# A change to a kernel

A Trainium2 kernel in raw Bass. Each change is traced through the code before it is run; then its result is given, and at the end why.

## The inputs

From the reference program:

~~~python
kernel_name = 'mk_metaformer_d1_conv_nchw96_f94f06'
~~~

The reference program's inputs, by name, type and shape:

~~~text
x: float32 [2, 96, 256, 256]
L0_conv_norm1_w: float32 [96]
L0_conv_norm1_b: float32 [96]
L0_conv_wq: float32 [96, 64]
L0_conv_wk: float32 [96, 64]
L0_conv_wv: float32 [96, 96]
L0_conv_wproj: float32 [96, 96]
L0_conv_norm2_w: float32 [96]
L0_conv_norm2_b: float32 [96]
L0_conv_fc1_w: float32 [96, 192]
L0_conv_fc1_b: float32 [192]
L0_conv_dw_w: float32 [192, 1, 5, 5]
L0_conv_dw_b: float32 [192]
L0_conv_fc2_w: float32 [192, 96]
L0_conv_fc2_b: float32 [96]
L0_ffn_W1: float32 [384, 96]
L0_ffn_b1: float32 [384]
L0_ffn_W2: float32 [96, 384]
L0_ffn_b2: float32 [96]
~~~

## The kernel

This version passes the check below. Parts that the changes do not touch are left out, as marked.

~~~python
import concourse.bass as bass
from concourse import mybir
from contextlib import ExitStack
import numpy as np
B, C, H, W = 2, 96, 256, 256
HEADS, DQ, DV = 4, 16, 24
MLP, FFN = 192, 384
PATCH, STEP = 16, 14
NPOS = 19
LAST = NPOS - 1
PULL = LAST * STEP - (H - PATCH)
NSTRIP = B * NPOS
TOK = PATCH * W
PT = PATCH * PATCH
HP = H + 4
NCH = 16
CW = TOK // NCH
fp32, bf16, fp16, fp8 = mybir.dt.float32, mybir.dt.bfloat16, mybir.dt.float16, mybir.dt.float8e5
ALU, ACT, AX = mybir.AluOpType, mybir.ActivationFunctionType, mybir.AxisListType
def hold(eng, passed, signal, count):
    eng.wait_ge(signal, count)
    eng.sem_inc(passed, 1)
def norm_stage(nc, x, ident, stat_sel, bcast_sel, xhat, rnorm, nblk=B * H * W // TOK):
    ctx = ExitStack()
    with ctx:
        def sb(name, shape, dt=fp32):
            return ctx.enter_context(nc.sbuf_tensor(name, shape, dt))
        def sem(name):
            return ctx.enter_context(nc.semaphore(name))
        X = [sb(f"X{i}", [C, TOK]) for i in range(2)]
        XH = [sb(f"XH{i}", [C, TOK]) for i in range(2)]
        SQ = sb("SQ", [C, 4, 2 * CW])
        STD = sb("STD", [C, CW])
        VR = sb("VR", [C, CW])
        RCP = sb("RCP", [C, 2, CW])
        RES = sb("RES", [C, 2, CW])
        PART = sb("PART", [C, CW], bf16)
        RB = sb("RB", [C, CW], bf16)
        EPS = sb("EPS", [C, 2])
        SSEL = sb("SSEL", [C, NCH, C])
        MEANW = sb("MEANW", [C, C])
        BSEL32 = sb("BSEL32", [C, NCH, C])
        BSEL = sb("BSEL", [C, NCH, C], bf16)
        P = ctx.enter_context(nc.psum_tensor("P0", [128, 8, 512], fp32))
# ... lines 45 to 51 left out
        VSTEPS = 7
        BPI = H * W // TOK
        pair = lambda j: slice(j * 2 * CW, (j + 1) * 2 * CW)
# ... lines 55 to 65 left out
            def where(i):
                b = sp.snap(i // BPI)
                return b, nc.s_assert_within(sp.snap(i - b * BPI), 0, BPI - 1, **in_image)
# ... lines 69 to 92 left out
        def pipeline(eng, front, back):
            front(0, 0, None)
            with eng.Fori(0, nblk // 2 - 1) as k:
                i = eng.snap(k * 2)
                front(1, i + 1, k)
                back(0, i)
                front(0, i + 2, k + 1)
                back(1, i + 1)
            front(1, nblk - 1, nblk // 2 - 1)
            back(0, nblk - 2)
            back(1, nblk - 1)
        @block.tensor
        def _(pe):
            T = nc.tensor
            pe.wait_ge(w_loaded, 48)
            pe.wait_ge(dve_init, 1)
            def front(par, i, k):
                pe.wait_ge(x_loaded[par], 16 if k is None else k * 16 + 16)
                def mean(j):
                    T.matmul(P[0:C, j % 4, :], MEANW[:, :], X[par][:, pair(j)], start=True, stop=True).then_inc(pe_mean, 1)
                for j in range(4):
                    mean(j)
# ... lines 115 to 123 left out
            def back(par, i):
                pe.wait_ge(dve_parts, i + 1)
                for j in range(8):
                    if j >= 2:
                        pe.wait_ge(dve_xh, i * 8 + (j - 1))
                    for c in (2 * j, 2 * j + 1):
                        m = T.matmul(P[0:C, 6 + j % 2, (c % 2) * CW:(c % 2 + 1) * CW], BSEL[:, c, :], RB[:, :], start=True, stop=True)
                    m.then_inc(pe_bc, 1)
            pipeline(pe, front, back)
        @block.scalar
        def _(act):
            A = nc.scalar
            act.wait_ge(dve_init, 1)
            def front(par, i, k):
                for j in range(8):
                    act.wait_ge(dve_cen, i * 8 + (j + 1))
                    if j >= 4:
                        act.wait_ge(pe_var, i * 8 + (j - 3))
                    A.activation(SQ[:, j % 4, :], XH[par][:, pair(j)], ACT.Square).then_inc(act_sq, 1)
                act.wait_ge(pe_var, i * 8 + 8)
                A.activation(STD[:, :], P[0:C, 4 + par, 0:CW], ACT.Sqrt, bias=EPS[:, 0:1]).then_inc(act_std, 1)
                act.wait_ge(dve_step, i * VSTEPS + 3)
                A.activation(STD[:, :], VR[:, :], ACT.Sqrt, bias=EPS[:, 1:2]).then_inc(act_std, 1)
            pipeline(act, front, lambda par, i: None)
        @block.vector
        def _(dve):
            V = nc.vector
# ... lines 151 to 154 left out
            def centre(par, i):
                for j in range(8):
                    dve.wait_ge(pe_mean, i * 8 + (j + 1))
                    V.tensor_tensor(XH[par][:, pair(j)], X[par][:, pair(j)], P[0:C, j % 4, :], ALU.subtract).then_inc(dve_cen, 1)
            def chain(par, i):
                v0 = i * VSTEPS
                steps = [0]
                def small(ins):
                    steps[0] += 1
                    ins.then_inc(dve_step, 1)
                    dve.wait_ge(dve_step, v0 + steps[0])
# ... lines 166 to 181 left out
            def back(par, i):
                for j in range(8):
                    dve.wait_ge(pe_bc, i * 8 + (j + 1))
                    V.tensor_tensor(XH[par][:, pair(j)], XH[par][:, pair(j)], P[0:C, 6 + j % 2, :], ALU.mult).then_inc(dve_xh, 1)
            centre(0, 0)
            chain(0, 0)
# ... lines 188 to 202 left out
QK_STEP = {2: 0, 3: 2, 4: 4, 5: 6, 6: 8, 7: 10, 0: 15, 1: 17}
OUT_STEP = {4: 1, 5: 3, 6: 5, 7: 7, 0: 12, 1: 14, 2: 16, 3: 18}
GROUPS = ((0, 5), (5, 10), (10, 15), (15, NPOS))
GROUP_STEP = (6, 11, 16, 1)
NCK = 8
CKC = W // NCK
CK = CKC * PATCH
def attention_stage(nc, xhat, rnorm, n1w, n1b, wq, wk, wv, wproj, ident, share, qrows, sums, x2map, nstrip=NSTRIP):
    ctx = ExitStack()
    with ctx:
        def sb(name, shape, dt=fp32):
            return ctx.enter_context(nc.sbuf_tensor(name, shape, dt))
        def sem(name):
            return ctx.enter_context(nc.semaphore(name))
        XH = sb("XHS", [C, 2, PATCH, W])
        RN = sb("RNS", [C, PATCH, W])
        Y = sb("Y", [C + 1, W, PATCH])
        QS = sb("QS", [128, TOK])
        KS = sb("KS", [128, TOK])
        QB = sb("QB", [128, TOK], bf16)
        KB = sb("KB", [128, TOK], bf16)
        ACCO = sb("ACCO", [128, W, PATCH])
        OS = sb("OS", [128, NPOS, PT])
        RB = sb("RBC", [128, 2, 5, PT])
        RS = sb("RSC", [128, 2, 5 * 8])
        SH = sb("SH", [128, NPOS * 8])
        TOP = sb("TOP", [128, 5 * STEP * STEP])
        TOP0 = sb("TOPA", [128, 2 * STEP])
        EDGE = sb("EDGE", [128, 5 * 2 * PATCH])
        EDGE0 = sb("EDGEA", [128, STEP * PATCH])
        WQKV = sb("WQKV", [C + 1, 2 * 128])
        RAW = sb("RAW", [C, 2 * 128])
        NW = sb("NW", [C, 2])
        WP = sb("WP", [128, C])
        IDN = sb("IDN", [128, 128])
        MSK = sb("MSK", [128, 1])
        QF = sb("QF", [128, PT])
        V = sb("V", [128, 2, 2, 128])
        NM = sb("NM", [128, 2, 128])
        PROB = sb("PROB", [128, 2, 4, 2 * PT])
        P = ctx.enter_context(nc.psum_tensor("P1", [128, 8, 512], fp32))
        B_S, B_ST, B_O, B_MV, B_CK = (0, 1, 2, 0), (3, 4), 5, 6, 7
        (w_loaded, x_loaded, rn_loaded, sh_loaded, stored) = (sem(n) for n in (
            "w_loaded", "x_loaded", "rn_loaded", "sh_loaded", "stored"))
        (sums_in, recip_out, rb_loaded, sp_passed) = (sem(n) for n in ("sums_in", "recip_out", "rb_loaded", "sp_passed"))
        ks_loaded = [sem(f"ks_loaded{i}") for i in range(4)]
        (dve_init, dve_w, dve_step, dve_qf, dve_max, dve_qb, dve_kb, dve_rs, dve_rsh, dve_out) = (sem(n) for n in (
            "dve_init", "dve_w", "dve_step", "dve_qf", "dve_max", "dve_qb", "dve_kb", "dve_rs", "dve_rsh", "dve_out"))
        (pe_bias, pe_qk, pe_v, pe_s, pe_mt, pe_st, pe_pv, pe_out) = (sem(n) for n in (
            "pe_bias", "pe_qk", "pe_v", "pe_s", "pe_mt", "pe_st", "pe_pv", "pe_out"))
        (act_qs, act_exp, act_os, act_v) = (sem(n) for n in ("act_qs", "act_exp", "act_os", "act_v"))
        (pool_y, pool_step, pool_grp, pool_passed) = (sem(n) for n in ("pool_y", "pool_step", "pool_grp", "pool_passed"))
        W_LOADS = 5 + 3 + HEADS
        PADS = 32
        NWINS = nstrip * NPOS
        assert nstrip % 2 == 0
        left = lambda j: min(j * STEP, W - PATCH)
        win = lambda j, a=0, b=PT: slice(left(j) * PATCH + a, left(j) * PATCH + b)
        ck = lambda c: slice(c * CK, (c + 1) * CK)
        last_win = lambda c: max(j for j in range(NPOS) if left(j) < (c + 1) * CKC)
        first_new = lambda j: (left(j) + PATCH - 1) // CKC
        heads = lambda t, o: t[:, o:o + 128].rearrange("c (h d) -> c h d", h=HEADS)
        in_image = dict(skip_runtime_bounds_check_because="windows and strips lie in the image by their shapes")
        def counter(eng, k):
            if k is None:
                return lambda s, per, off: s * per + off
            base = {}
            def count(s, per, off):
                if per not in base:
                    base[per] = eng.snap(k * (2 * per))
                return base[per] + (s * per + off)
            return count
        def strips(eng, body):
            body(0, counter(eng, None), None, False, True)
            with eng.Fori(0, nstrip // 2 - 1) as k:
                n = counter(eng, k)
                body(1, n, k, True, True)
                body(2, n, k, True, True)
            body(nstrip - 1, counter(eng, None), None, True, False)
        block = ctx.enter_context(nc.Block())
        @block.sync
        def _(sp):
            def load(dst, src):
                sp.dma_start(dst, src).then_inc(w_loaded, 16)
# ... lines 287 to 307 left out
            def place(s, k):
                if k is None:
                    return s // NPOS, s % NPOS, min(s % NPOS * STEP, H - PATCH)
                u = sp.snap(k * 2 + s)
                b = sp.snap(u // NPOS)
                i = nc.s_assert_within(sp.snap(u - b * NPOS), 0, LAST, **in_image)
                return b, i, nc.s_assert_within(sp.snap(i * STEP - (i // LAST) * PULL), 0, H - PATCH, **in_image)
            def keys(s, n, c):
                hold(sp, sp_passed, act_qs, n(s, NCK, c + 1))
                for h in range(HEADS):
                    sp.dma_start(KS[32 * h:32 * h + DQ, ck(c)], QS[32 * h + DQ:32 * h + 2 * DQ, ck(c)]).then_inc(ks_loaded[c % 4], 16)
            def spread(s, n, q, first):
                j0, j1 = GROUPS[q]
# ... lines 321 to 328 left out
                hold(sp, sp_passed, dve_rsh, n(s, 4, q + 1))
                sp.dma_start(sums[sl, 0:HEADS * PT * nw].rearrange("(p e) -> p e", p=128), RS[:, sl, 0:8 * nw]).then_inc(recip_out, 16)
                hold(sp, sp_passed, recip_out, n(s, 64, 16 * q + 16))
                for h in range(HEADS):
                    sp.dma_start(RB[32 * h:32 * h + 32, sl, 0:nw, :].rearrange("p j t -> p (j t)"),
                                 sums[sl:sl + 1, h * PT * nw:(h + 1) * PT * nw].to_broadcast([32, PT * nw])).then_inc(rb_loaded, 16)
            def store(s, k, side):
                b, i, r = place(s, k)
                half = slice(side * (W // 2), (side + 1) * (W // 2))
                src = XH[:, s % 2, :, half]
                if k is None:
                    dst = x2rows[:, b, 2 + r:2 + r + PATCH, half]
                else:
                    dst = x2rows[:, bass.ds(b, 1), bass.ds(nc.s_assert_within(sp.snap(r + 2), 2, H - PATCH + 2, **in_image), PATCH), half]\
                        .rearrange("c a r w -> c (a r) w")
                sp.dma_start(dst, src).then_inc(stored, 16)
            def fetch(s, k, side):
                b, i, r = next_place(s, k)
                half = slice(side * (W // 2), (side + 1) * (W // 2))
                if k is None:
                    src = xhat[:, b, r * W:r * W + TOK].rearrange("c (r w) -> c r w", w=W)
                else:
                    tok = bass.ds(nc.s_assert_within(sp.snap(r * W), 0, (H - PATCH) * W, **in_image), TOK)
                    src = xhat[:, bass.ds(b, 1), tok].rearrange("c a (r w) -> (c a) r w", w=W)
                sp.dma_start(XH[:, (s + 1) % 2, :, half], src[:, :, half]).then_inc(x_loaded, 16)
            def next_place(s, k):
                return place(s + 1, k)
            def body(s, n, k, prev, follow):
                keys(s, n, 2)
                if prev:
                    spread(s - 1, n, 3, False)
                    b, i, r = place(s, k)
                    sp.dma_start(SH[:, :], share[i, :, :] if k is None else share[bass.ds(i, 1), :, :].rearrange("a p e -> (a p) e"))\
                      .then_inc(sh_loaded, 16)
                if follow:
                    b, i, r = next_place(s, k)
                    hold(sp, sp_passed, pool_y, n(s, NCK, NCK))
                    src = rnorm[b:b + 1, r * W:r * W + TOK] if k is None else \
                        rnorm[bass.ds(b, 1), bass.ds(nc.s_assert_within(sp.snap(r * W), 0, (H - PATCH) * W, **in_image), TOK)]
                    sp.dma_start(flat(RN[:, :, :]), src.to_broadcast([C, TOK])).then_inc(rn_loaded, 16)
                keys(s, n, 3)
                keys(s, n, 4)
                spread(s, n, 0, not prev)
                keys(s, n, 5)
                hold(sp, sp_passed, stored, n(s, 32, PADS - 16 if prev else PADS))
                if prev:
                    hold(sp, sp_passed, dve_out, n(s, NCK, 0))
                    store(s - 1, k, 1)
                if follow:
                    fetch(s, k, 0)
                keys(s, n, 6)
                hold(sp, sp_passed, stored, n(s, 32, PADS))
                if follow:
                    fetch(s, k, 1)
                keys(s, n, 7)
                spread(s, n, 1, not prev)
                if follow:
                    keys(s + 1, n, 0)
                spread(s, n, 2, False)
                if follow:
                    keys(s + 1, n, 1)
                hold(sp, sp_passed, dve_out, n(s, NCK, 4))
                store(s, k, 0)
# ... lines 392 to 402 left out
        def _(pool):
            G = nc.gpsimd
            def fresh_y(s, n, c, first):
                x = slice(c * CKC, (c + 1) * CKC)
                if c == 0:
                    hold(pool, pool_passed, x_loaded, n(s, 32, 32))
                    hold(pool, pool_passed, rn_loaded, n(s, 16, 16))
                if not first:
                    hold(pool, pool_passed, pe_v, n(s - 1, NPOS, last_win(c) + 1))
                G.tensor_tensor(Y[0:C, x, :], XH[:, s % 2, :, x].rearrange("c r w -> c w r"), RN[:, :, x].rearrange("c r w -> c w r"),
                                ALU.mult).then_inc(pool_y, 1)
            split = lambda t, m: t.rearrange("p (x r) -> p x r", r=m)
            o_all = OS[:, :, :].rearrange("p j (x r) -> p j x r", r=PATCH)
            r_all = [RB[:, i, :, :].rearrange("p j (x r) -> p j x r", r=PATCH) for i in range(2)]
            def group(s, n, q, kind, step, prev):
                j0, j1 = GROUPS[q]
                jm = min(j1, LAST)
# ... lines 420 to 444 left out
                def put(ins):
                    done[0] += 1
                    ins.then_inc(pool_step, 1)
                def settle():
                    hold(pool, pool_passed, pool_step, step + done[0])
# ... lines 450 to 470 left out
                return done[0]
            def body(s, n, kind, kind_before, step, prev, follow):
                if prev:
                    step += group(s - 1, n, 3, kind_before, step, s > 1)
                step += group(s, n, 0, kind, step, prev)
                step += group(s, n, 1, kind, step, prev)
                if follow:
                    for c in range(4):
                        fresh_y(s + 1, n, c, False)
                step += group(s, n, 2, kind, step, prev)
                if follow:
                    for c in range(4, NCK):
                        fresh_y(s + 1, n, c, False)
                return step
            KINDS = [0 if i == 0 else 2 if i == LAST else 1 for i in range(NPOS)]
            STEPS_MID = (2 + 6) + (1 + 6) + (1 + 3) + (1 + 3)
# ... lines 487 to 512 left out
        def _(pe):
            T = nc.tensor
            pe.wait_ge(w_loaded, 16 * W_LOADS)
            T.matmul(P[C:C + 1, B_CK, 0:2 * 128], NW[:, 1:2], RAW[:, :], start=True, stop=True).then_inc(pe_bias, 1)
            pe.wait_ge(dve_w, 1)
            yf = Y[:, :, :].rearrange("c x r -> c (x r)")
            af = ACCO[:, :, :].rearrange("p x r -> p (x r)")
            def queries_keys(s, n, c, outs):
                pe.wait_ge(pool_y, n(s, NCK, c + 1))
                if c > 0 or s > 0:
                    pe.wait_ge(act_qs, n(s, NCK, c))
                if outs is not None:
                    pe.wait_ge(dve_out, outs)
                T.matmul(P[:, B_CK, :], WQKV[:, 0:128], yf[:, ck(c)], start=True, stop=True).then_inc(pe_qk, 1)
            def project(s, n, c, kept, outs):
                pe.wait_ge(pool_grp, n(s, 4, c // 2 + 1))
                pe.wait_ge(act_qs, kept)
                if outs is not None:
                    pe.wait_ge(dve_out, outs)
                T.matmul(P[0:C, B_CK, :], WP[:, :], af[:, ck(c)], start=True, stop=True).then_inc(pe_out, 1)
            def values(j):
                for half in range(2):
                    v = T.matmul(P[:, B_MV, PT + half * 128:PT + half * 128 + 128], yf[:, win(j, half * 128, half * 128 + 128)],
                                 WQKV[:, 128:256], start=True, stop=True)
                v.then_inc(pe_v, 1)
            def scores(j, *hs):
                for half in range(2):
                    for h in hs:
                        hr = slice(32 * h, 32 * h + 32)
                        m = T.matmul(P[:, B_S[h], half * PT:(half + 1) * PT],
                                     QB[hr, win(j, half * 128, half * 128 + 128)], KB[hr, win(j)], start=True, stop=True)
                m.then_inc(pe_s, 1)
            def maxima():
                for half in range(2):
                    m = T.transpose(P[:, B_MV, half * 128:half * 128 + 128], NM[:, half, :], IDN[:, :])
                m.then_inc(pe_mt, 1)
            def scores_t(j, pair):
                for half in range(2):
                    for h in (2 * pair, 2 * pair + 1):
                        hr = slice(32 * h, 32 * h + 32)
                        m = T.matmul(P[:, B_ST[h % 2], half * PT:(half + 1) * PT],
                                     KS[hr, win(j, half * 128, half * 128 + 128)], QF[hr, :], start=True, stop=True)
                m.then_inc(pe_st, 1)
            def weigh(par):
                for half in range(2):
                    for h in range(HEADS):
                        m = T.matmul(P[32 * h:32 * h + 32, B_O, 0:PT], V[:, par, half, 32 * h:32 * h + 32],
                                     PROB[:, par, h, half * PT:(half + 1) * PT],
                                     start=(half == 0), stop=(half == 1))
                m.then_inc(pe_pv, 1)
            def body(s, n, k, prev, follow):
                kept, outs = 2, -4
                for j in range(NPOS):
                    par = (s * NPOS + j) % 2
                    more = follow or j < LAST
                    nj = (j + 1) % NPOS
                    pe.wait_ge(dve_max, n(s, 4 * NPOS, 4 * j + 4))
                    pe.wait_ge(act_v, n(s, NPOS, j + 1))
                    maxima()
                    if more:
                        pe.wait_ge(dve_kb, n(s, NCK, NCK * ((j + 1) // NPOS) + first_new(nj) + 1))
                        scores(nj, 0, 1, 2)
                    for c, at in QK_STEP.items():
                        if at == j and (c > 1 or follow):
                            queries_keys(s + (c < 2), n, c, n(s, NCK, outs) if prev or outs > 0 else None)
                            kept += 1
                    for c, at in OUT_STEP.items():
                        if at == j and (c < 4 or prev):
                            project(s - (c > 3), n, c, n(s, NCK, kept), n(s, NCK, outs) if prev or outs > 0 else None)
                            outs += 1
                        elif at == j:
                            outs += 1
                    pe.wait_ge(dve_qf, n(s, NPOS, j + 1))
                    if prev or j > 0:
                        pe.wait_ge(act_exp, n(s, 4 * NPOS, 4 * j))
                    scores_t(j, 0)
                    if more:
                        pe.wait_ge(dve_max, n(s, 4 * NPOS, 4 * j + 5))
                        scores(nj, 3)
                    if prev or j > 0:
                        if prev or j > 1:
                            pe.wait_ge(act_os, n(s, NPOS, j - 1))
                        weigh(1 - par)
                    if more:
                        values(nj)
                    pe.wait_ge(act_exp, n(s, 4 * NPOS, 4 * j + 2))
                    scores_t(j, 1)
            n0 = counter(pe, None)
            queries_keys(0, n0, 0, None)
            queries_keys(0, n0, 1, None)
            pe.wait_ge(dve_kb, 1)
            scores(0, 0, 1, 2)
            values(0)
            pe.wait_ge(dve_max, 1)
            scores(0, 3)
            strips(pe, body)
            last = nstrip - 1
            pe.wait_ge(act_exp, 4 * NWINS)
            pe.wait_ge(act_os, NWINS - 1)
            weigh((NWINS - 1) % 2)
            for c in range(4, NCK):
                project(last, n0, c, nstrip * NCK, last * NCK + c)
        @block.scalar
        def _(act):
            A = nc.scalar
            def keep_qk(s, n, c, first):
                act.wait_ge(pe_qk, n(s, NCK, c + 1))
                if not first:
                    act.wait_ge(dve_qf, n(s - 1, NPOS, last_win(c) + 1))
                A.activation(QS[:, ck(c)], P[:, B_CK, :], ACT.Copy).then_inc(act_qs, 1)
            def keep_v(s, n, j, par):
                act.wait_ge(pe_v, n(s, NPOS, j + 1))
                A.activation(V[:, par, :, :], P[:, B_MV, PT:2 * PT].rearrange("p (a c) -> p a c", a=2), ACT.Copy).then_inc(act_v, 1)
            def keep_o(s, n, j, first):
                act.wait_ge(pe_pv, n(s, NPOS, j + 1))
                starts = [g[0] for g in GROUPS]
                if j in starts and not first:
                    act.wait_ge(pool_grp, n(s - 1, 4, starts.index(j) + 1))
                A.activation(OS[:, j, :], P[:, B_O, 0:PT], ACT.Copy).then_inc(act_os, 1)
            def body(s, n, k, prev, follow):
                for j in range(NPOS):
                    par = (s * NPOS + j) % 2
                    for c, at in QK_STEP.items():
                        if at == j and (c > 1 or follow):
                            keep_qk(s + (c < 2), n, c, not prev and c > 1)
                    for u in range(4):
                        if u == 2:
                            if prev and j == 0:
                                keep_o(s - 1, n, LAST, k is None and s == 1)
                            elif j > 0:
                                keep_o(s, n, j - 1, not prev)
                            if follow or j < LAST:
                                keep_v(s, n, j + 1, 1 - par)
                        if u % 2 == 0:
                            act.wait_ge(pe_st, n(s, 2 * NPOS, 2 * j + u // 2 + 1))
                        A.activation(PROB[:, par, u, :], P[:, B_ST[u % 2], :], ACT.Exp, scale=DQ ** -0.5).then_inc(act_exp, 1)
            n0 = counter(act, None)
            keep_qk(0, n0, 0, True)
            keep_qk(0, n0, 1, True)
            keep_v(0, n0, 0, 0)
            strips(act, body)
            keep_o(nstrip - 1, n0, LAST, False)
        @block.vector
        def _(dve):
            V_ = nc.vector
            V_.memset(RAW[:, :], 0.0)
            V_.memset(WP[:, :], 0.0)
            V_.memset(ACCO[:, :, :], 0.0)
            V_.memset(KS[:, :], 1.0)
            V_.memset(Y[C:C + 1, :, :], 1.0)
            V_.memset(NM[:, :, :], 0.0).then_inc(dve_init, 1)
            dve.wait_ge(w_loaded, 16 * W_LOADS)
            V_.tensor_scalar(WQKV[0:C, :], RAW[:, :], NW[:, 0:1], None, ALU.mult)
            dve.wait_ge(pe_bias, 1)
            V_.tensor_copy(WQKV[C:C + 1, :], P[C:C + 1, B_CK, 0:2 * 128]).then_inc(dve_step, 1)
            dve.wait_ge(dve_step, 1)
            V_.memset(heads(WQKV, 128)[C:C + 1, :, DV:DV + 1], 1.0).then_inc(dve_w, 1)
            def queries16(s, n, c):
                dve.wait_ge(act_qs, n(s, NCK, c + 1))
                V_.tensor_copy(QB[:, ck(c)], QS[:, ck(c)]).then_inc(dve_qb, 1)
            def keys16(s, n, c):
                dve.wait_ge(ks_loaded[c % 4], n(s, 2 * 64, 64 * (c // 4) + 64))
                V_.tensor_scalar(KB[:, ck(c)], KS[:, ck(c)], MSK[:, 0:1], None, ALU.mult).then_inc(dve_kb, 1)
            def query_row(s, n, j):
                dve.wait_ge(pe_mt, n(s, NPOS, j + 1))
                V_.scalar_tensor_tensor(QF[:, :], QS[:, win(j)], MSK[:, 0:1], P[:, B_MV, 0:PT], ALU.mult, ALU.subtract).then_inc(dve_qf, 1)
            def row_max(s, n, j):
                for u in range(4):
                    if u in (0, 3):
                        dve.wait_ge(pe_s, n(s, 2 * NPOS, 2 * j + u // 3 + 1))
                    V_.tensor_reduce(NM[:, :, 32 * u + DQ], P[:, B_S[u], :].rearrange("p (a m) -> p a m", a=2),
                                     axis=AX.X, op=ALU.max).then_inc(dve_max, 1)
            def shares(s, n, q, first):
                j0, j1 = GROUPS[q]
                r = RS[:, q % 2, 0:8 * (j1 - j0)]
                dve.wait_ge(sums_in, n(s, 256, 64 * q + 64))
                V_.reciprocal(r, r).then_inc(dve_rs, 1)
                if q == 0 and not first:
                    dve.wait_ge(sh_loaded, n(s, 16, 0))
                dve.wait_ge(dve_rs, n(s, 4, q + 1))
                V_.tensor_tensor(r, r, SH[:, 8 * j0:8 * j1], ALU.mult).then_inc(dve_rsh, 1)
            def residual(s, n, c):
                dve.wait_ge(pe_out, n(s, NCK, c + 1))
                x = XH[:, s % 2, :, c * CKC:(c + 1) * CKC]
                V_.tensor_tensor(x, P[0:C, B_CK, :].rearrange("c (w r) -> c r w", r=PATCH), x, ALU.add).then_inc(dve_out, 1)
            def body(s, n, k, prev, follow):
                for j in range(NPOS):
                    query_row(s, n, j)
                    if follow or j < LAST:
                        row_max(s, n, j + 1)
                    for c, at in QK_STEP.items():
                        if at == j - 1 and (c > 1 or follow):
                            queries16(s + (c < 2), n, c)
                    for c, at in OUT_STEP.items():
                        if at == j and (c < 4 or prev):
                            residual(s - (c > 3), n, c)
                    for q, at in enumerate(GROUP_STEP):
                        if at == j and (q < 3 or prev):
                            shares(s - (q > 2), n, q, not prev)
                    for c, at in QK_STEP.items():
                        if c == 1 and j == 0:
                            keys16(s, n, 1)
                        elif c != 1 and at == j - 2 and (c > 1 or follow):
                            keys16(s + (c < 2), n, c)
# ... lines 717 to 726 left out
RO, RI = 10, 14
WX, WI = 5, 9
NWIN = 52
WP2 = WX * NWIN + 4
MSTRIP = 26
MPULL = MSTRIP * RO - H
NS2 = B * MSTRIP
KW, MW = RI * WI, RO * WX
TI, TO = RI * WP2, RO * W
FT = 2 * W
NF = TO // FT
XF = 43
NX = (W + XF - 1) // XF
NL = RI * W // FT
NB = (NWIN + 7) // 8
NG = NWIN // 4
GP = 8
NCG = C // (2 * GP)
def map_stage(nc, x, n2w, n2b, fc1w, fc1b, dww, dwb, fc2w, fc2b, w1, b1, w2, b2, ident, stat_sel, bcast_sel, taps, inside,
              x2map, out, nstrip=NS2):
    ctx = ExitStack()
    with ctx:
        def sb(name, shape, dt=fp32):
            return ctx.enter_context(nc.sbuf_tensor(name, shape, dt))
        def sem(name):
            return ctx.enter_context(nc.semaphore(name))
        X2 = sb("X2", [C, RI * W])
        XN = sb("XN", [C + 1, WP2, RI])
        T = sb("T", [C, 3 * TO])
        Y1 = sb("Y1", [128, MLP, NWIN])
        WC = sb("WC", [KW + 1, MLP * MW + 64 - MW])
        Z2 = sb("Z2", [128, C, NWIN])
        Z = sb("Z", [C, 2, WX * NWIN * RO])
        SQ = sb("SQ2", [C, 4, FT])
        STD = sb("STD2", [C, CW])
        STD3 = sb("STD3", [C, CW])
        RCP = sb("RCP2", [C, CW])
        RES = sb("RES2", [C, CW])
        PART = sb("PART2", [C, CW], bf16)
        RB = [sb(f"RB2{i}", [C, CW], bf16) for i in range(2)]
# ... lines 767 to 770 left out
        EPS = sb("EPSB", [C, 1])
        NW = sb("NW2", [C, 3])
        FC1 = sb("FC1", [C + 1, MLP])
        FB = sb("FB", [C + 1, MLP])
# ... lines 775 to 777 left out
        BQ = sb("BQ", [128, 4], fp8)
        BF = sb("BF", [128, 4])
        IDN = sb("IDN2", [128, 128])
        SSEL = sb("SSEL2", [C, NCH - 1 + C])
        MEANW = sb("MEANW2", [C, C])
        BSEL = sb("BSEL2", [C, NCH, C], bf16)
        P = ctx.enter_context(nc.psum_tensor("P2", [128, 8, 512], fp32))
        y1f = Y1[:, :, :].rearrange("p c w -> p (c w)")
        TAPS = y1f[0:26, 0:MW * (KW + 1)].rearrange("t (m k) -> t m k", m=MW)
        DW = y1f[0:26, 6400:6400 + MLP]
# ... lines 788 to 791 left out
        BR = y1f[0:128, 9000:9004]
        xnf = XN[:, :, :].rearrange("c w r -> c (w r)")
        xrow = lambda j: XN[0:C, 2:2 + W, 2 * j:2 * j + 2]
        CN = Z2[0:C, :, :].rearrange("p c w -> p (c w)")[:, 0:TO]
# ... lines 796 to 808 left out
        W_LOADS = 21
        VSTEPS = 5
        NZ = 6
        def zcols(k):
            return k // NZ, k % NZ * 44, min(k % NZ * 44 + 44, WX * NWIN)
        fch = lambda j: slice(j * FT, (j + 1) * FT)
        def tch(half, j):
            return bass.ds(half + j * FT, FT)
        def half_of(eng, u):
            if isinstance(u, int):
                return u % 3 * TO
            return nc.s_assert_within(eng.snap((u - (u // 3) * 3) * TO), 0, 2 * TO, **in_image)
# ... lines 821 to 825 left out
            def load(dst, src):
                sp.dma_start(dst, src).then_inc(w_loaded, 16)
# ... lines 828 to 856 left out
            def top_of(t):
                return t * RO - (t // (MSTRIP - 1)) * MPULL
            def rows_of(u, b):
                return nc.s_assert_within(sp.snap(top_of(nc.s_assert_within(sp.snap(u - b * MSTRIP), 0, MSTRIP - 1, **in_image)) * W),
                                          0, (H - RO) * W, **in_image)
            def fetch_map(u):
                b = sp.snap(u // MSTRIP)
                sp.dma_start(X2[:, :], x2map[:, bass.ds(b, 1), bass.ds(rows_of(u, b), RI * W)]
                             .rearrange("c a n -> c (a n)")).then_inc(x2_loaded, 16)
            def store(u):
                b0 = sp.snap(u // MSTRIP)
                hold(sp, sp_passed, pool_out, sp.snap(u * NF + NF + 2))
                sp.dma_start(ov[:, bass.ds(b0, 1), bass.ds(rows_of(u, b0), TO)].rearrange("c a n -> c (a n)"),
                             T[:, bass.ds(half_of(sp, u), TO)]).then_inc(stored, 16)
# ... lines 871 to 896 left out
        def _(pool):
            G = nc.gpsimd
            def begin(u):
                n = u * 16 + 16 if isinstance(u, int) else pool.snap(u * 16 + 16)
                pool.wait_ge(xo_loaded, n)
                pool.wait_ge(x2_loaded, n)
                t = T[:, bass.ds(half_of(pool, u), TO)].rearrange("c (r w) -> c r w", w=W)
                G.tensor_tensor(t, t, X2[:, 2 * W:2 * W + TO].rearrange("c (r w) -> c r w", w=W), ALU.add).then_inc(pool_x, 1)
            def end(u):
                o0 = u * NF if isinstance(u, int) else pool.snap(u * NF)
                half = half_of(pool, u)
                for j in range(NF):
                    pool.wait_ge(dve_y, o0 + (j + 1))
                    G.tensor_tensor(T[:, tch(half, j)], T[:, tch(half, j)], Y16[:, j % 2, :], ALU.add).then_inc(pool_out, 1)
# ... lines 911 to 917 left out
        def _(pe):
            M = nc.tensor
# ... lines 920 to 926 left out
            def mean2(v, j):
                if j == 0:
                    pe.wait_ge(x2_loaded, v * 16 + 16)
                if j >= 2:
                    pe.wait_ge(dve_cen, v * NL + (j - 1))
                M.matmul(P[0:C, 4 + j % 2, :], MEANW[:, :], X2[:, fch(j)], start=True, stop=True).then_inc(pe_mean, 1)
            def var2(v, j):
                pe.wait_ge(act_sq, v * NL + (j + 1))
                for c in (2 * j, 2 * j + 1):
                    m = M.matmul(P[0:C, 7, 0:CW], SSEL[:, NCH - 1 - c:NCH - 1 - c + C], SQ[:, 2 + j % 2, (c % 2) * CW:(c % 2 + 1) * CW],
                                 start=(c == 0), stop=(c == RI - 1))
                m.then_inc(pe_var, 1)
            def spread2(v, j):
                if j == 0:
                    pe.wait_ge(dve_parts2, v + 1)
                if j >= 2:
                    pe.wait_ge(dve_xn, v * NL + (j - 1))
                for c in (2 * j, 2 * j + 1):
                    m = M.matmul(P[0:C, 5 + j % 2, (c % 2) * CW:(c % 2 + 1) * CW], BSEL[:, c, :], RB[0][:, :], start=True, stop=True)
                m.then_inc(pe_bc, 1)
            def fc2(nx, j):
                if j >= 2:
                    pe.wait_ge(dve_sum, nx + (j - 1))
                px = slice(XF * j * RO, min(XF * (j + 1), W) * RO)
                for half in range(2):
                    m = M.matmul(P[0:C, j % 2, 0:px.stop - px.start], FC2[:, half, :], Z[:, half, px], start=(half == 0), stop=(half == 1))
                m.then_inc(pe_fc2, 1)
            def mean3(half3, n5, nx, j):
                if j == 0:
                    pe.wait_ge(dve_sum, nx + NX)
                if j >= 2:
                    pe.wait_ge(dve_cen3, n5 + (j - 1))
                M.matmul(P[0:C, 2 + j % 2, :], MEANW[:, :], T[:, tch(half3, j)], start=True, stop=True).then_inc(pe_mean3, 1)
            def var3(n5, j):
                pe.wait_ge(act_sq3, n5 + (j + 1))
                for c in (2 * j, 2 * j + 1):
                    m = M.matmul(P[0:C, 4, 0:CW], SSEL[:, NCH - 1 - c:NCH - 1 - c + C], SQ[:, j % 2, (c % 2) * CW:(c % 2 + 1) * CW],
                                 start=(c == 0), stop=(c == 2 * NF - 1))
                m.then_inc(pe_var3, 1)
            def spread3(n5, j):
                if j >= 1:
                    pe.wait_ge(dve_t8, n5 + j)
                for c in (2 * j, 2 * j + 1):
                    m = M.matmul(P[0:C, 4, (c % 2) * CW:(c % 2 + 1) * CW], BSEL[:, c, :], RB[1][:, :], start=True, stop=True)
                m.then_inc(pe_bc3, 1)
            def hidden(n5, j):
                hold(pe, pe_passed, dve_t8, n5 + (j + 1))
                if j >= 1:
                    hold(pe, pe_passed, act_h, n5 + j)
                for f in range(3):
                    m = M.matmul(P[:, f, :], W1Q[:, f * 128:(f + 1) * 128], T8[:, j % 2, :], start=True, stop=True)
                m.then_inc(pe_h, 1)
            def output(n5, j):
                hold(pe, pe_passed, dve_h8, n5 + (j + 1))
                if j >= 1:
                    hold(pe, pe_passed, act_y, n5 + j)
                for f in range(3):
                    m = M.matmul(P[0:C, 3, :], W2Q[:, f, :], H8[:, f, :], start=(f == 0), stop=(f == 2))
                m.then_inc(pe_y, 1)
            def windows(v, *rs):
                for r in rs:
                    if r == 0:
                        pe.wait_ge(in_loaded, v * 16 + 16)
                        pe.wait_ge(dve_xn, v * NL + NL)
                    if r >= 3:
                        pe.wait_ge(act_win, v * (2 * NG) + (r - 2))
                    for i in range(2):
                        w = 2 * r + i
                        m = M.matmul(P[0:KW, 5 + (r + 2) % 3, i * MLP:(i + 1) * MLP],
                                     xnf[:, RI * WX * w:RI * WX * w + KW], FC1[:, :], start=True, stop=True)
                    m.then_inc(pe_win, 1)
            def second_half(n1, n5, nx, half3, v):
                def beside(piece, *js):
                    if v is not None:
                        for j in js:
                            piece(v, j)
# ... lines 1003 to 1052 left out
                def beside(piece, *js):
                    if v is not None:
                        for j in js:
                            piece(v, j)
# ... lines 1057 to 1107 left out
        def _(act):
            A = nc.scalar
            act.wait_ge(dve_w, 1)
            def square2(v, j):
                act.wait_ge(dve_cen, v * NL + (j + 1))
                if j >= 2:
                    act.wait_ge(pe_var, v * NL + (j - 1))
                A.activation(SQ[:, 2 + j % 2, :], X2[:, fch(j)], ACT.Square).then_inc(act_sq, 1)
            def std2(v):
                act.wait_ge(pe_var, v * NL + NL)
                A.activation(STD[:, :], P[0:C, 7, 0:CW], ACT.Sqrt, bias=EPS[:, 0:1]).then_inc(act_std, 1)
            def square3(n5, j):
                act.wait_ge(dve_cen3, n5 + (j + 1))
                if j >= 2:
                    act.wait_ge(pe_var3, n5 + (j - 1))
                A.activation(SQ[:, j % 2, :], CN[:, fch(j)], ACT.Square).then_inc(act_sq3, 1)
            def hidden16(n5, j):
                act.wait_ge(pe_h, n5 + (j + 1))
                if j >= 1:
                    act.wait_ge(dve_h8, n5 + j)
                A.activation(H16[:, :, :], P[:, 0:3, :], ACT.Copy).then_inc(act_h, 1)
            def out16(n5, j):
                act.wait_ge(pe_y, n5 + (j + 1))
                act.wait_ge(pool_out, n5 + max(2, j + 1))
                A.activation(Y16[:, j % 2, :], P[0:C, 3, :], ACT.Copy).then_inc(act_y, 1)
            def windows(v, *rs):
                for r in rs:
                    act.wait_ge(pe_win, v * (2 * NG) + (r + 1))
                    A.activation(Y1[0:KW, :, 2 * r:2 * r + 2],
                                 P[0:KW, 5 + (r + 2) % 3, 0:2 * MLP].rearrange("p (w c) -> p c w", w=2), ACT.Gelu).then_inc(act_win, 1)
# ... lines 1138 to 1153 left out
                def beside(*rs):
                    if v is not None:
                        windows(v, *rs)
# ... lines 1157 to 1192 left out
        def _(dve):
            V = nc.vector
# ... lines 1195 to 1218 left out
                def small(ins):
                    steps[0] += 1
                    ins.then_inc(dve_step, 1)
                    fill(steps[0])
                    dve.wait_ge(dve_step, v0 + steps[0])
# ... lines 1224 to 1232 left out
            def centre2(v, j):
                if j == 0:
                    dve.wait_ge(pool_x, v + 1)
                dve.wait_ge(pe_mean, v * NL + (j + 1))
                V.tensor_tensor(X2[:, fch(j)], X2[:, fch(j)], P[0:C, 4 + j % 2, :], ALU.subtract).then_inc(dve_cen, 1)
            def scale2(v, j):
                dve.wait_ge(pe_bc, v * NL + (j + 1))
                V.tensor_tensor(xrow(j), X2[:, fch(j)].rearrange("c (r w) -> c w r", w=W),
                                P[0:C, 5 + j % 2, :].rearrange("c (r w) -> c w r", w=W), ALU.mult).then_inc(dve_xn, 1)
            def add_fc2(half3, nx, j):
                dve.wait_ge(pe_fc2, nx + (j + 1))
                x0, x1 = XF * j, min(XF * (j + 1), W)
                t = T[:, bass.ds(half3, TO)].rearrange("c (y x) -> c y x", x=W)[:, :, x0:x1]
                V.scalar_tensor_tensor(t, P[0:C, j % 2, 0:(x1 - x0) * RO].rearrange("c (x y) -> c y x", y=RO), NW[:, 2:3], t,
                                       ALU.add, ALU.add).then_inc(dve_sum, 1)
            def centre3(half3, n5, j):
                dve.wait_ge(pe_mean3, n5 + (j + 1))
                V.tensor_tensor(CN[:, fch(j)], T[:, tch(half3, j)], P[0:C, 2 + j % 2, :], ALU.subtract).then_inc(dve_cen3, 1)
            def scale3(n5, j):
                hold(dve, dve_passed, pe_bc3, n5 + (j + 1))
                if j >= 2:
                    hold(dve, dve_passed, pe_h, n5 + (j - 1))
                V.tensor_tensor(T8[:, j % 2, :], CN[:, fch(j)], P[0:C, 4, :], ALU.mult, saturate=False).then_inc(dve_t8, 1)
            def hidden8(n5, j):
                if j >= 1:
# ... lines 1258 to 1268 left out
            def out16(n5, j):
                dve.wait_ge(act_y, n5 + (j + 1))
                V.tensor_scalar(Y16[:, j % 2, :], Y16[:, j % 2, :], BF[0:C, 3:4], None, ALU.add).then_inc(dve_y, 1)
            def back(n7, *qs):
                for q in qs:
                    w0, nw = 8 * q, min(8, NWIN - 8 * q)
                    bank = 4 + 2 * (q % 2)
                    dve.wait_ge(pe_zt, n7 + (q + 1))
                    p = P[0:C, bank:bank + 2, :].rearrange("c a (w h m) -> c (a w) h m", w=4, h=2)
                    for half in range(2):
                        z = Z[:, half, MW * w0:MW * (w0 + nw)].rearrange("c (w m) -> c w m", m=MW)
                        V.tensor_tensor(z, p[:, 0:nw, half, 0:MW], z, ALU.add).then_inc(dve_z, 1)
            def first_half(n7, steps2, v):
                if v is None:
                    back(n7, *range(NB))
                    return
                for j in range(NL):
                    centre2(v, j)
                dve.wait_ge(act_std, v + 1)
                parts(STD, RB[0], CW, steps2, dve_parts2, lambda i: back(n7, i - 1))
                back(n7, 5, 6)
            def second_half(n1, n5, nx, half3, steps3, v):
                def beside(piece, *js):
                    if v is not None:
                        for j in js:
                            piece(v, j)
# ... lines 1295 to 1332 left out
def constants():
# ... lines 1334 to 1350 left out
    share = np.stack([np.concatenate([np.tile(np.concatenate(row[a:b]).reshape(32, -1), (HEADS, 1)) for a, b in GROUPS], 1)
# ... lines 1352 to 1366 left out
def kernel(**inputs):
# ... lines 1368 to 1373 left out
    t = {n: nc.dram_tensor(n, a.shape, fp32, kind="ExternalInput").ap() for n, a in arrays.items()}
# ... lines 1375 to 1377 left out
    xhat = nc.dram_tensor("xhat", (C, B, H * W), fp32, kind="Internal").ap()
    rnorm = nc.dram_tensor("rnorm", (B, H * W), fp32, kind="Internal").ap()
    sums = nc.dram_tensor("sums", (2, HEADS * 5 * PT), fp32, kind="Internal").ap()
    x2map = nc.dram_tensor("x2map", (C, B, HP * W), fp32, kind="Internal").ap()
    out = nc.dram_tensor("out", (B, C, H, W), fp32, kind="ExternalOutput").ap()
# ... lines 1383 to 1391 left out
~~~

## The check

Each version is built for the chip and then run in the instruction-level simulator with its race detector on. The run must end, and the outputs must be finite and agree with the reference within bounds. A version can fail by a data race, a semaphore race, a deadlock, NaN or inf, wrong values, a read of memory that it has not written, or a refusal by the build. The simulator fills memory that was never written with NaN and refuses most reads of bytes that still belong to an earlier tile.

## Change 1, to the kernel above

~~~diff
--- before.py
+++ after.py
@@ -241,7 +241,7 @@
         NM = sb("NM", [128, 2, 128])
         PROB = sb("PROB", [128, 2, 4, 2 * PT])
         P = ctx.enter_context(nc.psum_tensor("P1", [128, 8, 512], fp32))
-        B_S, B_ST, B_O, B_MV, B_CK = (0, 1, 2, 0), (3, 4), 5, 6, 7
+        B_ST, B_S, B_MT, B_OV, B_CK = (0, 1, 2, 3), (4, 5, 4, 5), 5, 6, 7
         (w_loaded, x_loaded, rn_loaded, sh_loaded, stored) = (sem(n) for n in (
             "w_loaded", "x_loaded", "rn_loaded", "sh_loaded", "stored"))
         (sums_in, recip_out, rb_loaded, sp_passed) = (sem(n) for n in ("sums_in", "recip_out", "rb_loaded", "sp_passed"))
@@ -532,7 +532,7 @@
                 T.matmul(P[0:C, B_CK, :], WP[:, :], af[:, ck(c)], start=True, stop=True).then_inc(pe_out, 1)
             def values(j):
                 for half in range(2):
-                    v = T.matmul(P[:, B_MV, PT + half * 128:PT + half * 128 + 128], yf[:, win(j, half * 128, half * 128 + 128)],
+                    v = T.matmul(P[:, B_OV, PT + half * 128:PT + half * 128 + 128], yf[:, win(j, half * 128, half * 128 + 128)],
                                  WQKV[:, 128:256], start=True, stop=True)
                 v.then_inc(pe_v, 1)
             def scores(j, *hs):
@@ -544,19 +544,19 @@
                 m.then_inc(pe_s, 1)
             def maxima():
                 for half in range(2):
-                    m = T.transpose(P[:, B_MV, half * 128:half * 128 + 128], NM[:, half, :], IDN[:, :])
+                    m = T.transpose(P[:, B_MT, half * 128:half * 128 + 128], NM[:, half, :], IDN[:, :])
                 m.then_inc(pe_mt, 1)
-            def scores_t(j, pair):
+            def scores_t(j):
                 for half in range(2):
-                    for h in (2 * pair, 2 * pair + 1):
+                    for h in range(HEADS):
                         hr = slice(32 * h, 32 * h + 32)
-                        m = T.matmul(P[:, B_ST[h % 2], half * PT:(half + 1) * PT],
+                        m = T.matmul(P[:, B_ST[h], half * PT:(half + 1) * PT],
                                      KS[hr, win(j, half * 128, half * 128 + 128)], QF[hr, :], start=True, stop=True)
                 m.then_inc(pe_st, 1)
             def weigh(par):
                 for half in range(2):
                     for h in range(HEADS):
-                        m = T.matmul(P[32 * h:32 * h + 32, B_O, 0:PT], V[:, par, half, 32 * h:32 * h + 32],
+                        m = T.matmul(P[32 * h:32 * h + 32, B_OV, 0:PT], V[:, par, half, 32 * h:32 * h + 32],
                                      PROB[:, par, h, half * PT:(half + 1) * PT],
                                      start=(half == 0), stop=(half == 1))
                 m.then_inc(pe_pv, 1)
@@ -567,11 +567,10 @@
                     more = follow or j < LAST
                     nj = (j + 1) % NPOS
                     pe.wait_ge(dve_max, n(s, 4 * NPOS, 4 * j + 4))
-                    pe.wait_ge(act_v, n(s, NPOS, j + 1))
                     maxima()
                     if more:
                         pe.wait_ge(dve_kb, n(s, NCK, NCK * ((j + 1) // NPOS) + first_new(nj) + 1))
-                        scores(nj, 0, 1, 2)
+                        scores(nj, 0)
                     for c, at in QK_STEP.items():
                         if at == j and (c > 1 or follow):
                             queries_keys(s + (c < 2), n, c, n(s, NCK, outs) if prev or outs > 0 else None)
@@ -583,32 +582,35 @@
                         elif at == j:
                             outs += 1
                     pe.wait_ge(dve_qf, n(s, NPOS, j + 1))
+                    if more:
+                        scores(nj, 1)
                     if prev or j > 0:
                         pe.wait_ge(act_exp, n(s, 4 * NPOS, 4 * j))
-                    scores_t(j, 0)
+                    scores_t(j)
                     if more:
-                        pe.wait_ge(dve_max, n(s, 4 * NPOS, 4 * j + 5))
-                        scores(nj, 3)
+                        pe.wait_ge(dve_max, n(s, 4 * NPOS, 4 * j + 6))
+                        scores(nj, 2, 3)
+                    pe.wait_ge(act_v, n(s, NPOS, j + 1))
+                    if prev or j > 1:
+                        pe.wait_ge(act_os, n(s, NPOS, j - 1))
                     if prev or j > 0:
-                        if prev or j > 1:
-                            pe.wait_ge(act_os, n(s, NPOS, j - 1))
                         weigh(1 - par)
                     if more:
                         values(nj)
-                    pe.wait_ge(act_exp, n(s, 4 * NPOS, 4 * j + 2))
-                    scores_t(j, 1)
             n0 = counter(pe, None)
             queries_keys(0, n0, 0, None)
             queries_keys(0, n0, 1, None)
             pe.wait_ge(dve_kb, 1)
-            scores(0, 0, 1, 2)
+            scores(0, 0)
+            scores(0, 1)
+            pe.wait_ge(dve_max, 2)
+            scores(0, 2, 3)
             values(0)
-            pe.wait_ge(dve_max, 1)
-            scores(0, 3)
             strips(pe, body)
             last = nstrip - 1
             pe.wait_ge(act_exp, 4 * NWINS)
             pe.wait_ge(act_os, NWINS - 1)
+            pe.wait_ge(act_v, NWINS)
             weigh((NWINS - 1) % 2)
             for c in range(4, NCK):
                 project(last, n0, c, nstrip * NCK, last * NCK + c)
@@ -622,30 +624,28 @@
                 A.activation(QS[:, ck(c)], P[:, B_CK, :], ACT.Copy).then_inc(act_qs, 1)
             def keep_v(s, n, j, par):
                 act.wait_ge(pe_v, n(s, NPOS, j + 1))
-                A.activation(V[:, par, :, :], P[:, B_MV, PT:2 * PT].rearrange("p (a c) -> p a c", a=2), ACT.Copy).then_inc(act_v, 1)
+                A.activation(V[:, par, :, :], P[:, B_OV, PT:2 * PT].rearrange("p (a c) -> p a c", a=2), ACT.Copy).then_inc(act_v, 1)
             def keep_o(s, n, j, first):
                 act.wait_ge(pe_pv, n(s, NPOS, j + 1))
                 starts = [g[0] for g in GROUPS]
                 if j in starts and not first:
                     act.wait_ge(pool_grp, n(s - 1, 4, starts.index(j) + 1))
-                A.activation(OS[:, j, :], P[:, B_O, 0:PT], ACT.Copy).then_inc(act_os, 1)
+                A.activation(OS[:, j, :], P[:, B_OV, 0:PT], ACT.Copy).then_inc(act_os, 1)
             def body(s, n, k, prev, follow):
                 for j in range(NPOS):
                     par = (s * NPOS + j) % 2
                     for c, at in QK_STEP.items():
                         if at == j and (c > 1 or follow):
                             keep_qk(s + (c < 2), n, c, not prev and c > 1)
+                    act.wait_ge(pe_st, n(s, NPOS, j + 1))
                     for u in range(4):
-                        if u == 2:
-                            if prev and j == 0:
-                                keep_o(s - 1, n, LAST, k is None and s == 1)
-                            elif j > 0:
-                                keep_o(s, n, j - 1, not prev)
-                            if follow or j < LAST:
-                                keep_v(s, n, j + 1, 1 - par)
-                        if u % 2 == 0:
-                            act.wait_ge(pe_st, n(s, 2 * NPOS, 2 * j + u // 2 + 1))
-                        A.activation(PROB[:, par, u, :], P[:, B_ST[u % 2], :], ACT.Exp, scale=DQ ** -0.5).then_inc(act_exp, 1)
+                        A.activation(PROB[:, par, u, :], P[:, B_ST[u], :], ACT.Exp, scale=DQ ** -0.5).then_inc(act_exp, 1)
+                    if follow or j < LAST:
+                        keep_v(s, n, j + 1, 1 - par)
+                    if prev and j == 0:
+                        keep_o(s - 1, n, LAST, k is None and s == 1)
+                    elif j > 0:
+                        keep_o(s, n, j - 1, not prev)
             n0 = counter(act, None)
             keep_qk(0, n0, 0, True)
             keep_qk(0, n0, 1, True)
@@ -675,11 +675,11 @@
                 V_.tensor_scalar(KB[:, ck(c)], KS[:, ck(c)], MSK[:, 0:1], None, ALU.mult).then_inc(dve_kb, 1)
             def query_row(s, n, j):
                 dve.wait_ge(pe_mt, n(s, NPOS, j + 1))
-                V_.scalar_tensor_tensor(QF[:, :], QS[:, win(j)], MSK[:, 0:1], P[:, B_MV, 0:PT], ALU.mult, ALU.subtract).then_inc(dve_qf, 1)
+                V_.scalar_tensor_tensor(QF[:, :], QS[:, win(j)], MSK[:, 0:1], P[:, B_MT, 0:PT], ALU.mult, ALU.subtract).then_inc(dve_qf, 1)
             def row_max(s, n, j):
                 for u in range(4):
-                    if u in (0, 3):
-                        dve.wait_ge(pe_s, n(s, 2 * NPOS, 2 * j + u // 3 + 1))
+                    if u < 3:
+                        dve.wait_ge(pe_s, n(s, 3 * NPOS, 3 * j + u + 1))
                     V_.tensor_reduce(NM[:, :, 32 * u + DQ], P[:, B_S[u], :].rearrange("p (a m) -> p a m", a=2),
                                      axis=AX.X, op=ALU.max).then_inc(dve_max, 1)
             def shares(s, n, q, first):
~~~

### Trace

1. The diff, hunk by hunk.
- Banks: `B_ST` = 0,1,2,3; `B_S` = 4,5,4,5; `B_MT` = 5; `B_OV` = 6; `B_CK` stays 7.
- `values` writes bank 6, columns 256:512.
- `maxima` writes bank 5, columns 0:256.
- `scores_t` does four heads, one bank each, one `pe_st` increment per window.
- `weigh` writes bank 6, columns 0:256.
- PE body: the `act_v` wait moves down to just before `weigh`; `scores` splits into head 0, head 1, heads 2+3; the `dve_max` wait becomes `4 * j + 6`; the `act_exp` wait at `4 * j + 2` goes.
- PE prologue: three `scores` calls, a wait `dve_max >= 2`, then `values(0)`; the epilogue adds `act_v >= NWINS`.
- ACT: `keep_v` and `keep_o` read bank 6; the body runs four Exp, then `keep_v`, then `keep_o`.
- DVE: `query_row` reads bank 5; `row_max` waits on `pe_s` with period `3 * NPOS`.

2. Semaphore counts. With w = s·19 + j, each window's scores raise `pe_s` three times, so window w's head 0 gives 3w+1, head 1 gives 3w+2, heads 2+3 give 3w+3. `row_max` waits `3 * j + u + 1` for u < 3, and u = 3 is covered by the wait of u = 2. `row_max(s, n, j + 1)` at j = 18 gives 57s + 57 + u + 1, the first window of the next strip. `pe_st` rises once per window and ACT waits w+1. `dve_max` rises four times per window: window w+1's head 0 is 4w+5, head 1 is 4w+6. The counts agree.

3. Bank 5 has three writers per step. Does any meet a DVE read? Step w opens with `dve_max >= 4w+4`, so the reduces of window w over banks 4 and 5 are complete before `maxima()` writes bank 5 and `scores(nj, 0)` writes bank 4. `query_row` reads bank 5 after `pe_mt >= w+1`; the PE meanwhile touches banks 4 and 7. `scores(nj, 1)` writes bank 5 after `dve_qf >= w+1`, the completion of that read. `scores(nj, 2, 3)` rewrites banks 4 and 5 after `dve_max >= 4w+6`, which covers both earlier reduces. In the prologue `dve_max >= 2` does the same job. Last step, w = 721: no scores, only `maxima`. Every write is behind its reader's increment.

4. Row tiles. Heads run on row tiles 0, 32, 64, 96. The Trainium skill, PSUM — Partial Sum Buffer, warns that different row tiles must not write one bank together. Heads 2 and 3 go to banks 4 and 5; the four `scores_t` heads go to four banks. Successive writers of bank 4 (tile 0, tile 64) and bank 5 (transpose, tile 32, tile 96) have a semaphore wait on a reader between them, as step 3 shows.

5. Banks 0–3. `scores_t` of step w waits `act_exp >= 4w`, all Exp of window w−1. The removed wait at `4 * j + 2` guarded reuse of banks 3 and 4 inside a step, which no longer occurs. `QF` is rewritten by `query_row(w+1)` after `pe_mt >= w+2`; that `maxima` follows `scores_t(w)`, and the Trainium skill, TensorE: Matmul & The Clock Gate, states that matmuls start and end in program order. `PROB[par]` is written by Exp(w) after `pe_st >= w+1`, which follows `weigh` of window w−2 in step w−1. These hold.

6. Bank 6, counters. PE step w runs `weigh` of window w−1 (`pe_pv` becomes w) and `values(w+1)` (`pe_v` becomes w+2). ACT step w runs `keep_v(w+1)` (`act_v` becomes w+2) and then `keep_o(w−1)` (`act_os` becomes w). Step 0 has no `keep_o`; step 1 raises `act_os` to 1; step 2 raises it to 2.

7. ACT reads against the same step's PE writes. `keep_v(w+1)` waits `pe_v >= w+2`, so both `weigh` and `values` of step w are complete, and `keep_o(w−1)` is issued behind that wait. Within one step the bank is quiet while ACT reads.

8. ACT reads against the next step's PE writes. `weigh` in step w overwrites bank 6 columns 0:256, which `keep_o(w−2)` in ACT step w−1 reads. That read raises `act_os` to w−1. The PE waits `pe.wait_ge(act_os, n(s, NPOS, j - 1))`, which is w−1. At w = 2 the wait is 1, met by `keep_o(0)`. At w = 19 (s = 1, j = 0) it is 18; ACT step 18 runs `keep_o(17)`, the eighteenth. At w = 1 the wait is skipped and no `keep_o` has been issued. `act_v >= w+1` is met by `keep_v(w)` in ACT step w−1; at w = 0 it is the prologue's `keep_v(0)`. Both reads are complete before `weigh` and `values` write. Epilogue: `act_os >= 721` is `keep_o(720)`, `act_v >= 722` is `keep_v(721)`, and the last `keep_o` waits `pe_pv >= 722`.

9. Accumulation flags in bank 6. `weigh` starts four groups, one per quadrant, finishes them at half 1, and only then `values` issues `start=True`. That clears bits and not data, so columns 0:256 keep the sums for `keep_o`. The two `values` halves are single matmuls. No open group is cut.

10. `V` slots. `keep_v(w+1)` writes `V[:, 1 - par]`, the slot of window w−1, which `weigh(1 - par)` reads in PE step w. Its wait `pe_v >= w+2` lies behind that `weigh` in matmul order. `weigh` of window w−1 needs `keep_v(w−1)`, count w, and has w+1.

11. `NM`. `row_max(w+1)` overwrites columns that `maxima` of step w reads; `query_row(w)` waits `pe_mt >= w+1` first on the same engine. The order stands.

12. Deadlock. PE step w needs `dve_qf >= w+1`, which needs `pe_mt`. It needs `dve_max >= 4w+6`, which needs `pe_s >= 3w+5`, issued earlier in the step. It needs ACT step w−1 complete, which needs `pe_st >= w`, `pe_v >= w+1`, `pe_pv >= w−1`, all from PE step w−1 or before. `project` waits `act_qs >= kept`, which includes a `keep_qk` at the head of ACT step w when `QK_STEP` and `OUT_STEP` share a step; their values (0,2,4,6,8,10,15,17 against 1,3,5,7,12,14,16,18) share none. `keep_qk` at the head of ACT step w needs `pe_qk` from PE step w, issued before any wait on ACT step w.

13. Waits through Pool and SP. `keep_o` moves later only inside its own ACT step, and its `pool_grp` wait refers to the previous strip: for j = 15, group 3 of strip s−1, fed by `shares` at DVE step 1. `fresh_y` waits on `pe_v`, still raised in the same PE step. The waits inside `group`, `spread` and the DVE prologue are partly left out and are not guessed at; no step index of any increment has changed.

14. Legality and space. No buffer grows; all banks are within 0–7, each output fits one bank, and `query_row` has one PSUM input.

15. Weighing. No race, miscount or cycle was found in the printed lines. The riskiest new access is `scores(nj, 1)` writing bank 5 while `query_row` could still read the transposed maxima there; `pe.wait_ge(dve_qf, n(s, NPOS, j + 1))` closes it. Next is bank 6 shared by `weigh`, `values` and two ACT copies, closed by the `act_v` and `act_os` waits. The forecast is that this version passes.

Verdict before the run: it passes the check (chance of passing: 88 in 100).

### Result

The version passed the check. It also gave the right result on a Trainium2 chip.

## Why change 1 passed

A near version failed with a data race:

~~~text
PsumBankConflict: PSUM bank conflict (core 0): Activation READ(P1) and the earlier PE WRITE(P1) both use PSUM bank 6, partitions 0-31, and nothing orders them: the earlier instruction is PE instruction #1342 and engine Activation is only synchronized with PE instructions through #1340.
Prior Instruction I-3134 :  PE Matmult out=[dt.float32@P1_set+3456:[[4096, 128], [1, 128]]] in=[dt.float32@WQKV_set+128:[[256, 97], [1, 128]], dt.float32@Y_set+576:[[4096, 97], [1, 128]]] start_tensor_calc=True stop_tensor_calc=True tile_size=(128, 128) tile_position=(0, 0)  update:S[pe_v]++1
[cut]
~~~

From that version to this one:

~~~diff
--- before.py
+++ after.py
@@ -641,10 +641,10 @@
                     for u in range(4):
                         A.activation(PROB[:, par, u, :], P[:, B_ST[u], :], ACT.Exp, scale=DQ ** -0.5).then_inc(act_exp, 1)
+                    if follow or j < LAST:
+                        keep_v(s, n, j + 1, 1 - par)
                     if prev and j == 0:
                         keep_o(s - 1, n, LAST, k is None and s == 1)
                     elif j > 0:
                         keep_o(s, n, j - 1, not prev)
-                    if follow or j < LAST:
-                        keep_v(s, n, j + 1, 1 - par)
             n0 = counter(act, None)
             keep_qk(0, n0, 0, True)
~~~

Bank 6 now has two PE writers in one step, `weigh(1 - par)` and then `values(nj)`, and two ACT readers. The Trainium skill, PSUM — Partial Sum Buffer, gives the rule: two engines on one bank and quadrant collide even at disjoint columns. Of the PE's increments `keep_o` itself waits only on `pe_pv`, which `weigh` raises while `values` is still to write columns 256:512. The order of the ACT body keeps it right: `keep_v(s, n, j + 1, 1 - par)` comes first, and its `act.wait_ge(pe_v, n(s, NPOS, j + 1))` holds ACT until `values` has completed. `keep_o` is issued behind that wait.

The near version put `keep_o` first. Its message names I-3134, a PE matmul of `WQKV` and `Y` that updates `pe_v`: the second half of `values`. Offset 3456 is 6·512 + 384. ACT was synchronized through #1340 and the write was #1342, a gap that fits the two matmuls of `values`. The reader's line is cut; only `keep_v` and `keep_o` read bank 6 on ACT, and `keep_v` waits on the `pe_v` increment of this matmul, so the reader is `keep_o`, reading columns 0:256. In the original kernel `B_O` was 5 and `B_MV` was 6, so separate banks protected that read. By the skill page such an overlap raises an error or corrupts reads on the chip; no chip run of the near version is shown.

The trace in hindsight. Step 7 decided it: `keep_v(w+1)` waits `pe_v >= w+2`, and `keep_o(w−1)` stands behind that wait, the very order the near version lost. Step 8 closed the other direction, with `act_os >= w−1` and `act_v >= w+1`. Step 15 ranked bank 5 first and credited bank 6 to the `act_v` and `act_os` waits alone; the near version's run shows that bank 6 also hangs on the order from step 7. Step 13 rested on left-out lines of `group`, `spread` and the DVE prologue; the passing run ended, so no deadlock arose there.

To carry over. When a change packs two matmul outputs into one PSUM bank, check that each reader of that bank waits, itself or through an earlier wait on its engine, for the last PE write to the bank before it, not only for the write of its own columns.
